# Routing softmax of the second half of the tokens: exponentials taken on GpSimd as a power of e instead of on ScalarE

A Trainium2 kernel in raw Bass, reviewed for correctness before it was run.

## The reference

~~~python
import numpy as np
import jax
import jax.numpy as jnp
def _softmax(x, axis=-1):
    return jax.nn.softmax(x, axis=axis)
def _gelu(x):
    return jax.nn.gelu(x, approximate=True)
def _silu(x):
    return jax.nn.silu(x)
def _sigmoid(x):
    return jax.nn.sigmoid(x)
def _layernorm(x, axis=-1, eps=1e-05):
    m = jnp.mean(x, axis=axis, keepdims=True)
    v = jnp.var(x, axis=axis, keepdims=True)
    return (x - m) / jnp.sqrt(v + eps)
def _scatter_add(tgt, idx, src, axis=0):
    return tgt.at[idx].add(src)
def _segment_sum(src, seg, n):
    return jax.ops.segment_sum(src, seg, n)
kernel_name = 'mk_seq_postln_d1_jaxref_r8_546702'
def setup_inputs(seed: int=0):
    np.random.seed(seed)
    _w = jnp.asarray
    def _L0_attn_setup():
        import jax, jax.numpy as jnp
        import numpy as np
        B, T, E, H, W = (2, 256, 128, 16, 128)
        D = E // H
        SCALE = 1.0 / float(np.sqrt(D))
        def _sliding_window_mask(t, window):
            i = jnp.arange(t)[:, None]
            j = jnp.arange(t)[None, :]
            return (j <= i) & (j >= i - window + 1)
        key = jax.random.key(seed)
        k1, k2, k3 = jax.random.split(key, 3)
        x = jax.random.normal(k1, (B, T, E), dtype=jnp.float32)
        w_qkv = jax.random.normal(k2, (3 * E, E), dtype=jnp.float32) * 0.02
        w_out = jax.random.normal(k3, (E, E), dtype=jnp.float32) * 0.02
        return {'x': x, 'w_qkv': w_qkv, 'w_out': w_out}
    _L0_attn_in = _L0_attn_setup()
    def _L0_ffn_setup():
        import jax, jax.numpy as jnp
        import numpy as np
        D, H, E, K = (128, 128, 8, 2)
        def _moe(x, router_w, w_in, b_in, w_out, b_out):
            B, S, Dm = x.shape
            T = B * S
            x2 = x.reshape(T, Dm)
            logits = x2 @ router_w
            probs = jax.nn.softmax(logits, axis=-1)
            top_p, top_e = jax.lax.top_k(probs, K)
            flat_e = top_e.reshape(-1)
            flat_p = top_p.reshape(-1)
            tok = jnp.repeat(jnp.arange(T), K)
            order = jnp.argsort(flat_e)
            se, sp, st = (flat_e[order], flat_p[order], tok[order])
            xd = x2[st]
            N = xd.shape[0]
            h = jnp.zeros((N, H), x.dtype)
            for e in range(E):
                m = (se == e)[:, None]
                h = h + jnp.where(m, jax.nn.gelu(xd @ w_in[e] + b_in[e]), 0.0)
            y = jnp.zeros((N, Dm), x.dtype)
            for e in range(E):
                m = (se == e)[:, None]
                y = y + jnp.where(m, h @ w_out[e] + b_out[e], 0.0)
            y = y * sp[:, None]
            out = jnp.zeros((T, Dm), x.dtype).at[st].add(y)
            return out.reshape(B, S, Dm)
        key = jax.random.key(seed)
        ks = jax.random.split(key, 5)
        s = lambda k, shape, scale: jax.random.normal(k, shape, dtype=jnp.float32) * scale
        return {'input_batch': s(ks[0], (2, 64, D), 1.0), 'router_w': s(ks[1], (D, E), D ** (-0.5)), 'w_in': s(ks[2], (E, D, H), D ** (-0.5)), 'b_in': jnp.zeros((E, H), jnp.float32), 'w_out': s(ks[3], (E, H, D), H ** (-0.5)), 'b_out': jnp.zeros((E, D), jnp.float32)}
    _L0_ffn_in = _L0_ffn_setup()
    _d = {'L0_attn_x': _L0_attn_in['x'], 'L0_attn_w_qkv': _L0_attn_in['w_qkv'], 'L0_attn_w_out': _L0_attn_in['w_out'], 'L0_ffn_router_w': _L0_ffn_in['router_w'], 'L0_ffn_w_in': _L0_ffn_in['w_in'], 'L0_ffn_b_in': _L0_ffn_in['b_in'], 'L0_ffn_w_out': _L0_ffn_in['w_out'], 'L0_ffn_b_out': _L0_ffn_in['b_out']}
    _x0 = _d['L0_attn_x']
    _d['L0_attn_x'] = jax.random.normal(jax.random.fold_in(jax.random.key(seed), 1), (8, 256, 128), dtype=_x0.dtype)
    del _x0
    return _d
def reference(L0_attn_x, L0_attn_w_qkv, L0_attn_w_out, L0_ffn_router_w, L0_ffn_w_in, L0_ffn_b_in, L0_ffn_w_out, L0_ffn_b_out):
    def _L0_attn_ref(x, w_qkv, w_out):
        import jax, jax.numpy as jnp
        import numpy as np
        B, T, E, H, W = (2, 256, 128, 16, 128)
        D = E // H
        SCALE = 1.0 / float(np.sqrt(D))
        def _sliding_window_mask(t, window):
            i = jnp.arange(t)[:, None]
            j = jnp.arange(t)[None, :]
            return (j <= i) & (j >= i - window + 1)
        b, t, e = x.shape
        qkv = x @ w_qkv.T
        q, k, v = jnp.split(qkv, 3, axis=-1)
        def to_heads(a):
            return a.reshape(b, t, H, D).transpose(0, 2, 1, 3)
        q, k, v = (to_heads(q), to_heads(k), to_heads(v))
        att = jnp.einsum('bhqd,bhkd->bhqk', q, k) * jnp.float32(SCALE)
        allowed = _sliding_window_mask(t, W)
        att = jnp.where(allowed[None, None], att, jnp.float32(-jnp.inf))
        att = jax.nn.softmax(att, axis=-1)
        out = jnp.einsum('bhqk,bhkd->bhqd', att, v)
        out = out.transpose(0, 2, 1, 3).reshape(b, t, e)
        return out @ w_out.T
    def _L0_ffn_ref(input_batch, router_w, w_in, b_in, w_out, b_out):
        import jax, jax.numpy as jnp
        import numpy as np
        D, H, E, K = (128, 128, 8, 2)
        def _moe(x, router_w, w_in, b_in, w_out, b_out):
            B, S, Dm = x.shape
            T = B * S
            x2 = x.reshape(T, Dm)
            logits = x2 @ router_w
            probs = jax.nn.softmax(logits, axis=-1)
            top_p, top_e = jax.lax.top_k(probs, K)
            flat_e = top_e.reshape(-1)
            flat_p = top_p.reshape(-1)
            tok = jnp.repeat(jnp.arange(T), K)
            order = jnp.argsort(flat_e)
            se, sp, st = (flat_e[order], flat_p[order], tok[order])
            xd = x2[st]
            N = xd.shape[0]
            h = jnp.zeros((N, H), x.dtype)
            for e in range(E):
                m = (se == e)[:, None]
                h = h + jnp.where(m, jax.nn.gelu(xd @ w_in[e] + b_in[e]), 0.0)
            y = jnp.zeros((N, Dm), x.dtype)
            for e in range(E):
                m = (se == e)[:, None]
                y = y + jnp.where(m, h @ w_out[e] + b_out[e], 0.0)
            y = y * sp[:, None]
            out = jnp.zeros((T, Dm), x.dtype).at[st].add(y)
            return out.reshape(B, S, Dm)
        return _moe(input_batch, router_w, w_in, b_in, w_out, b_out)
    x = L0_attn_x
    x = _layernorm(x + _L0_attn_ref(x, L0_attn_w_qkv, L0_attn_w_out), axis=-1)
    x = _layernorm(x + _L0_ffn_ref(x, L0_ffn_router_w, L0_ffn_w_in, L0_ffn_b_in, L0_ffn_w_out, L0_ffn_b_out), axis=-1)
    return x
_drawn_inputs = setup_inputs
def setup_inputs(seed=0):
    import zlib
    import numpy as np
    out = dict(_drawn_inputs(seed))
    spreads = {'L0_ffn_b_in': (0.0, 0.28), 'L0_ffn_b_out': (0.0, 0.1)}
    factors = {'L0_attn_w_qkv': 4.406, 'L0_attn_w_out': 3.755}
    for name, (base, spread) in spreads.items():
        noise = np.random.default_rng([zlib.crc32(name.encode()), seed]).standard_normal(out[name].shape)
        drawn = base * np.exp(spread * noise) if base else spread * noise
        out[name] = jnp.asarray(drawn.astype(out[name].dtype))
    for name, factor in factors.items():
        out[name] = (out[name] * factor).astype(out[name].dtype)
    return out
~~~

## The kernel before

This version passed the check below.

Parts that the change does not touch are left out, as marked.

~~~python
import concourse.bass as bass
from concourse import mybir
from contextlib import ExitStack
F32 = mybir.dt.float32
F32R = mybir.dt.float32r
BF16 = mybir.dt.bfloat16
ALU = mybir.AluOpType
ACT = mybir.ActivationFunctionType
X_AXIS = mybir.AxisListType.X
P = 128
B = 8
T = 256
E = 128
H = 16
D = E // H
NX = 8
PARTS = 3
PRODUCTS = ((0, 1), (0, 0), (0, 2), (1, 0), (1, 1), (2, 0))
ROWS = len(PRODUCTS) * D
KROWS = ROWS + PARTS
GB = 32
PAIRS = H // 2
QUADS = H // 4
TILES = B * T // P
CH = 512
CT = CH // P
NCH = B * T // CH
VW = 32
SCALE = 1.0 / float(D) ** 0.5
EPS = 1e-5
LOAD_WARM_UP = 8
WARM_UP = 30
MASKED = -(2.0 ** 100)
TWO_BF16_ONES = 1.0019378662109375
STACKS = 4
TURN_MAX, VALUES, S2, PV = 8, 12, 11, 15
COPY_O, TURN_O, TURN_ATTN, PROJECT_OUT, TURN_X1, LOGITS = 22, 23, 25, 26, 30, 31
PROJECT_QK = -14
LAST_S1, LAST_S2 = 8 * B - 1, 8 * B - 1 + S2
SCORE_JOBS = {0: (False, 0), 1: (True, 0), 2: (True, 2), 4: (False, 4), 5: (True, 4), 6: (True, 6)}
JOBS = 2 * len(SCORE_JOBS)
def batch_at(slot, offset):
    b, r = divmod(slot - offset, 8)
    return b if r == 0 and 0 <= b < B else None
def pair_at(slot):
    n = slot - S2
    return divmod(n, PAIRS) if 0 <= n < B * PAIRS else None
def quad_at(slot):
    n, r = divmod(slot - PV, 2)
    return divmod(n, QUADS) if r == 0 and 0 <= n < B * QUADS else None
def jobs_at(slot):
    b, r = divmod(slot, 8)
    if b >= B or r not in SCORE_JOBS:
        return None
    second, pair = SCORE_JOBS[r]
    return b, second, pair, b * JOBS + 2 * list(SCORE_JOBS).index(r)
def attention_moe(nc, x_t, x, wqkv_t, wout_t, router_w, w_in, b_in_t, w_out, b_out, out):
    scratch = nc.dram_tensor("scratch", [2, 2, ROWS, 2, PAIRS * T], BF16, kind="Internal").ap()
    with ExitStack() as ctx:
        def sb(name, shape, dt=F32):
            return ctx.enter_context(nc.sbuf_tensor(name, shape, dt))
        def sem(name):
            return ctx.enter_context(nc.semaphore(name))
        score_bank = [ctx.enter_context(nc.psum_tensor(f"score_bank{i}", [P, 512], F32)) for i in range(3)]
        st = ctx.enter_context(nc.psum_tensor("st", [P, 2, 512], F32))
        o_bank = ctx.enter_context(nc.psum_tensor("o_bank", [P, 512], F32))
        misc = [ctx.enter_context(nc.psum_tensor(f"misc{i}", [P, 512], F32)) for i in range(2)]
        hid_bank = [score_bank[0][:, :], score_bank[1][:, :]]
        y_bank = [score_bank[2][:, :], st[:, 0, :], st[:, 1, :], o_bank[:, :]]
        gate_bank, bias_bank = misc
        ident = sb("ident", [P, P])
        ident_bf = sb("ident_bf", [P, P], BF16)
        minus_bf = sb("minus_bf", [P, P], BF16)
        edges = sb("edges", [P, 3, 64], BF16)
        idle_rows = sb("idle_rows", [P, CH], BF16)
        half_power = sb("half_power", [P, CT])
        wqkv_sb = sb("wqkv_sb", [P, 3 * E])
        wout_sb = sb("wout_sb", [P, E])
        router_sb = sb("router_sb", [P, NX])
        b_in_sb = sb("b_in_sb", [P, NX])
        b_out_rows = sb("b_out_rows", [PARTS * GB, E])
        b_out_rest = sb("b_out_rest", [PARTS * GB, E])
        b_out_part = sb("b_out_part", [PARTS * GB, E], BF16)
        b_out_stack = sb("b_out_stack", [PARTS * GB, E], BF16)
        w_in_sb = sb("w_in_sb", [P, NX, P])
        w_in_hi = sb("w_in_hi", [P, NX, P], F32R)
        w_in_lo = sb("w_in_lo", [P, NX, P], F32R)
        w_out_sb = sb("w_out_sb", [P, NX, E])
        x_t_sb = sb("x_t_sb", [P, B * T])
        x_sb = sb("x_rows", [P, TILES, E])
        parts = [sb(f"parts{i}", [P, PARTS, 2, T], BF16) for i in range(2)]
        qs = [sb(f"qs{i}", [P, PAIRS, T], BF16) for i in range(STACKS)]
        ks = [sb(f"ks{i}", [P, PAIRS, T], BF16) for i in range(STACKS)]
        v_sb = [sb(f"v{i}", [P, 2, H, VW]) for i in range(2)]
        max_parts = [sb(f"max_parts{i}", [P, 2, 2, PARTS, PAIRS]) for i in range(2)]
        max_t = sb("max_t", [2 * PARTS * PAIRS, T], BF16)
        probs = [sb(f"probs{g}", [P, 3, 4, P]) for g in range(QUADS)]
        o_t = sb("o_t", [P, 2, T])
        inv_sum = sb("inv_sum", [P, 2, H])
        attn = sb("attn", [P, 2, E])
        attn_t = sb("attn_t", [P, T])
        resid = sb("resid", [P, 2, E])
        stats = sb("stats", [P, 2, 6])
        moments = sb("moments", [P, 2, 2])
        var_eps = sb("var_eps", [P, 2])
        rstd = sb("rstd", [P, 2])
        x1 = sb("x1_rows", [P, TILES, E])
        x1_t = sb("x1_t", [P, T])
        x1_hi = sb("x1_hi", [P, B * T], F32R)
        x1_lo = sb("x1_lo", [P, B * T], F32R)
        logits = sb("logits", [P, TILES, NX])
        route = [sb(f"route{i}", [P, TILES, NX]) for i in range(6)]
        row_stat = [sb(f"row_stat{i}", [P, TILES]) for i in range(6)]
        rank_w = sb("rank_w", [P, TILES, NX])
        gate = sb("gate", [P, TILES, NX])
        gate_rest = sb("gate_rest", [P, CT, NX])
        gate_parts = sb("gate_parts", [P, CT, PARTS, GB], BF16)
        gate_t = sb("gate_t", [PARTS * GB, CH], BF16)
        hid = [sb(f"hid{i}", [P, CH]) for i in range(2)]
        stats2 = sb("stats2", [P, CT, 6])
        moments2 = sb("moments2", [P, CT, 2])
        var2 = sb("var2", [P, CT])
        rstd2 = sb("rstd2", [P, CT])
        shift2 = sb("shift2", [P, CT])
        y_sb = sb("y_sb", [P, CT, E])
        qkv_w_loaded, out_w_loaded, moe_w_loaded = sem("qkv_w_loaded"), sem("out_w_loaded"), sem("moe_w_loaded")
        x_t_loaded = [sem(f"x_t_loaded{i}") for i in range(4)]
        x_loaded = sem("x_loaded")
        base_ready, consts_ready, half_ready = sem("base_ready"), sem("consts_ready"), sem("half_ready")
        idle_zeroed, ones_ready = sem("idle_zeroed"), sem("ones_ready")
        v_zeroed, v_ones = sem("v_zeroed"), sem("v_ones")
        qk_projected, v_projected = sem("qk_projected"), sem("v_projected")
        part_top, part_rest, part_mid, part_low = sem("part_top"), sem("part_rest"), sem("part_mid"), sem("part_low")
        scratch_written = [sem(f"scratch_written{i}") for i in range(2)]
        stacked = [sem(f"stacked{i}") for i in range(STACKS)]
        max_stacked = [sem(f"max_stacked{i}") for i in range(STACKS)]
        v_padded = sem("v_padded")
        scores_ready, maxima = sem("scores_ready"), sem("maxima")
        max_rested, max_split = sem("max_rested"), sem("max_split")
        max_turned, max_copied = sem("max_turned"), sem("max_copied")
        st_ready, exp_done, masked, pv_done = sem("st_ready"), sem("exp_done"), sem("masked"), sem("pv_done")
        o_copied, o_turned, sums_inverted, normed = sem("o_copied"), sem("o_turned"), sem("sums_inverted"), sem("normed")
        attn_turned, attn_copied, projected = sem("attn_turned"), sem("attn_copied"), sem("projected")
        resid_done, stats_done, moments_done = sem("resid_done"), sem("stats_done"), sem("moments_done")
        eps_added, rstd_done, x1_done = sem("eps_added"), sem("rstd_done"), sem("x1_done")
        x1_turned, x1_copied, x1_hi_done, x1_lo_done = sem("x1_turned"), sem("x1_copied"), sem("x1_hi_done"), sem("x1_lo_done")
        logits_ready, logits_copied = sem("logits_ready"), sem("logits_copied")
        w_hi_done, w_lo_done = sem("w_hi_done"), sem("w_lo_done")
        routing, route_shifted, route_exp, gate_done = sem("routing"), sem("route_shifted"), sem("route_exp"), sem("gate_done")
        rank_ready = sem("rank_ready")
        b_out_loaded = sem("b_out_loaded")
        b_out_zeroed, b_out_steps, gate_pad, gate_split = sem("b_out_zeroed"), sem("b_out_steps"), sem("gate_pad"), sem("gate_split")
        gate_turned, gate_copied, bias_ready = sem("gate_turned"), sem("gate_copied"), sem("bias_ready")
        hid_ready, gelu_done, y_ready, y_added = sem("hid_ready"), sem("gelu_done"), sem("y_ready"), sem("y_added")
        bias_added, stats2_done, moments2_done = sem("bias_added"), sem("stats2_done"), sem("moments2_done")
# ... lines 156 to 159 left out
        EARLY, LATE = slice(0, TILES // 2), slice(TILES // 2, TILES)
# ... lines 161 to 170 left out
                sp.dma_start(bass.AP(scratch.tensor, at, [[T, P], [step * E * T, len(places)], [1, T]]),
                             parts[b % 2][:, part, operand, :].unsqueeze(1).to_broadcast([P, len(places), T])).then_inc(scratch_written[b % 2], 16)
            def write_parts(b):
                if b >= 2:
                    sp.wait_ge(stacked[(b - 2) % STACKS], 64 * ((b - 2) // STACKS + 1))
                sp.wait_ge(part_top, b + 1)
                copies(b, 0, 0)
                copies(b, 1, 0)
                sp.wait_ge(part_mid, b + 1)
                copies(b, 0, 1)
                copies(b, 1, 1)
                sp.wait_ge(part_low, b + 1)
                q_at, k_at = PRODUCTS.index((2, 0)), len(PRODUCTS) + PRODUCTS.index((0, 2))
                at = scratch.offset + (b % 2 * 2 * len(PRODUCTS) + q_at) * E * T
                sp.dma_start(bass.AP(scratch.tensor, at, [[T, P], [(k_at - q_at) * E * T, 2], [1, T]]),
                             parts[b % 2][:, 2, :, :]).then_inc(scratch_written[b % 2], 16)
            def stack(b):
                sp.wait_ge(scratch_written[b % 2], 80 * (b // 2 + 1))
                if b >= STACKS:
                    sp.wait_ge(st_ready, PAIRS * (b - STACKS + 1))
                for i, operand in enumerate((qs, ks)):
                    for r in range(2):
                        sp.dma_start(operand[b % STACKS][64 * r:64 * r + ROWS, :, :],
                                     scratch[b % 2, i, :, r, :].rearrange("a (n t) -> a n t", n=PAIRS)).then_inc(stacked[b % STACKS], 16)
            def stack_max(b):
                sp.wait_ge(max_copied, b + 1)
                for r in range(2):
                    sp.dma_start(qs[b % STACKS][64 * r + ROWS:64 * r + KROWS, :, :],
                                 max_t[r * PARTS * PAIRS:(r + 1) * PARTS * PAIRS, :]).then_inc(max_stacked[b % STACKS], 16)
            sp.dma_start(wqkv_sb[:, :], wqkv_t).then_inc(qkv_w_loaded, 16)
            sp.dma_start(x_t_sb[:, 0:T], x_t[:, 0:T]).then_inc(x_t_loaded[0], 16)
            sp.dma_start(x_t_sb[:, T:2 * T], x_t[:, T:2 * T]).then_inc(x_t_loaded[1], 16)
            sp.dma_start(x_t_sb[:, 2 * T:4 * T], x_t[:, 2 * T:4 * T]).then_inc(x_t_loaded[2], 16)
            sp.wait_ge(b_out_zeroed, 1)
            for i in range(PARTS):
                sp.dma_start(b_out_rows[i * GB:i * GB + PARTS * NX, :],
                             bass.AP(b_out.tensor, b_out.offset, [[0, PARTS], [E, NX], [1, E]])).then_inc(b_out_loaded, 16)
            write_parts(0)
            sp.wait_ge(ones_ready, 1)
            stack(0)
            write_parts(1)
            sp.wait_ge(ones_ready, 2)
            stack(1)
            sp.dma_start(x_t_sb[:, 4 * T:B * T], x_t[:, 4 * T:B * T]).then_inc(x_t_loaded[3], 16)
            sp.dma_start(wout_sb[:, :], wout_t).then_inc(out_w_loaded, 16)
            sp.dma_start(router_sb[:, :], router_w).then_inc(moe_w_loaded, 16)
            sp.dma_start(b_in_sb[:, :], b_in_t).then_inc(moe_w_loaded, 16)
            sp.dma_start(x_sb[:, :, :], x.rearrange("(n p) e -> p n e", p=P)).then_inc(x_loaded, 16)
            sp.wait_ge(ones_ready, STACKS)
            for slot in range(LAST_S1 + 2):
                b = batch_at(slot, TURN_MAX)
                if b is not None:
                    stack_max(b)
                b = batch_at(slot, PROJECT_QK + 2)
                if b is not None:
                    write_parts(b)
                b = batch_at(slot, PROJECT_QK + 3)
                if b is not None:
                    stack(b)
                if slot == 3:
                    sp.dma_start(w_in_sb[:, :, :], w_in.rearrange("e d h -> d e h")).then_inc(moe_w_loaded, 16)
                    sp.dma_start(w_out_sb[:, :, :], w_out.rearrange("e h d -> h e d")).then_inc(moe_w_loaded, 16)
            for c in range(NCH):
                for half in range(2):
                    sp.wait_ge(y_normed, c * CT + 2 * half + 2)
                    at = c * CH + half * (CH // 2)
                    sp.dma_start(out[at:at + CH // 2, :].rearrange("(n p) e -> p n e", p=P),
                                 y_sb[:, 2 * half:2 * half + 2, :]).then_inc(stored[half], 16)
            for half in range(2):
                sp.wait_ge(stored[half], NCH * 16)
        @block.gpsimd
        def _(pool):
            pool.memset(b_out_rows[:, :], 0.0).then_inc(b_out_zeroed, 1)
            for m in (ident, ident_bf, minus_bf):
                pool.memset(m[:, :], 0.0).then_inc(base_ready, 1)
            pool.memset(edges[:, 0:2, :], 0.0).then_inc(base_ready, 1)
            pool.memset(edges[:, 2, :], MASKED).then_inc(base_ready, 1)
            pool.memset(half_power[:, :], -0.5).then_inc(half_ready, 1)
            pool.wait_ge(base_ready, 5)
            for m, one in ((minus_bf, -1.0), (ident_bf, 1.0)):
                pool.affine_select(out=m[:, :], in_=m[:, :], compare_op=ALU.not_equal, fill=one, base=0,
                                   pattern=[[-1, P]], channel_multiplier=1).then_inc(consts_ready, 1)
            for lo in (0, 64):
                pool.wait_ge(consts_ready, 2 + lo // 32)
                before, after = edges[lo:lo + 64, 0, :], edges[lo:lo + 64, 1, :]
                pool.affine_select(out=before, in_=before, compare_op=ALU.is_gt, fill=MASKED, base=0,
                                   pattern=[[1, 64]], channel_multiplier=-1).then_inc(consts_ready, 1)
                pool.affine_select(out=after, in_=after, compare_op=ALU.is_ge, fill=MASKED, base=0,
                                   pattern=[[-1, 64]], channel_multiplier=1).then_inc(consts_ready, 1)
            pool.wait_ge(consts_ready, 6)
            pool.affine_select(out=ident[:, :], in_=ident[:, :], compare_op=ALU.not_equal, fill=1.0, base=0,
                               pattern=[[-1, P]], channel_multiplier=1).then_inc(consts_ready, 1)
            for par in range(2):
                pool.memset(v_sb[par][:, :, :, :], 0.0).then_inc(v_zeroed, 1)
            pool.wait_ge(v_zeroed, 2)
            for par in range(2):
                for kt in range(2):
                    for s in range(2):
                        ones = v_sb[par][:, kt, :, :].rearrange("p (t s j) c -> p t s j c", t=2, s=2)[:, :, s, :, (D + 1) * s + D]
                        pool.memset(ones, 1.0).then_inc(v_ones, 1)
            for e in range(NX):
                pool.memset(rank_w[:, :, e:e + 1], float(NX - e)).then_inc(rank_ready, 1)
            pool.memset(gate_parts[:, :, :, :], 0.0).then_inc(gate_pad, 1)
            def stack_b_out():
                pool.wait_ge(b_out_loaded, 16 * PARTS)
                pool.tensor_copy(b_out_part[:, :], b_out_rows[:, :]).then_inc(b_out_steps, 1)
                pool.wait_ge(b_out_steps, 1)
                pool.tensor_tensor(b_out_rest[:, :], b_out_rows[:, :], b_out_part[:, :], ALU.subtract).then_inc(b_out_steps, 1)
                pool.tensor_copy(b_out_stack[0:GB, :], b_out_rows[0:GB, :]).then_inc(b_out_steps, 1)
                pool.wait_ge(b_out_steps, 3)
                pool.tensor_copy(b_out_part[:, :], b_out_rest[:, :]).then_inc(b_out_steps, 1)
                pool.wait_ge(b_out_steps, 4)
                pool.tensor_copy(b_out_stack[GB:2 * GB, :], b_out_rest[GB:2 * GB, :]).then_inc(b_out_steps, 1)
                pool.wait_ge(b_out_steps, 5)
                pool.tensor_tensor(b_out_stack[2 * GB:3 * GB, :], b_out_rest[2 * GB:3 * GB, :], b_out_part[2 * GB:3 * GB, :],
                                   ALU.subtract).then_inc(b_out_steps, 1)
                pool.wait_ge(b_out_steps, 6)
            def split_gates(c):
                def block(a):
                    return gate_parts[:, :, :, a * NX:(a + 1) * NX]
                def thrice(ap):
                    return ap.unsqueeze(2).to_broadcast([P, CT, PARTS, NX])
                own = gate[:, c * CT:(c + 1) * CT, :]
                pool.wait_ge(gate_done, 1 + c // 2)
                if c:
                    pool.wait_ge(gate_turned, c)
                pool.tensor_copy(block(0), thrice(own)).then_inc(gate_split, 1)
                pool.wait_ge(gate_split, c * 4 + 1)
                pool.tensor_tensor(gate_rest[:, :, :], own, gate_parts[:, :, 0, 0:NX], ALU.subtract).then_inc(gate_split, 1)
                pool.wait_ge(gate_split, c * 4 + 2)
                pool.tensor_copy(block(1), thrice(gate_rest[:, :, :])).then_inc(gate_split, 1)
                pool.wait_ge(gate_split, c * 4 + 3)
                pool.tensor_tensor(block(2), thrice(gate_rest[:, :, :]), block(1), ALU.subtract).then_inc(gate_split, 1)
            def first_deviation(b):
                pool.wait_ge(moments_done, 2 * b + 2)
                if b:
                    pool.wait_ge(x1_done, 2 * b)
                pool.tensor_scalar(var_eps[:, :], moments[:, :, 1], EPS, None, ALU.add).then_inc(eps_added, 1)
                pool.wait_ge(eps_added, b + 1)
                pool.tensor_tensor(rstd[:, :], var_eps[:, :], half_power[:, 0:2], ALU.pow).then_inc(rstd_done, 1)
            def mask_probs(b, g):
                pool.wait_ge(exp_done, PAIRS * b + 2 * g + 2)
                own, other = probs[g][:, 0:3:2, :, :], probs[g][:, 1, :, :]
                pool.affine_select(out=own, in_=own, compare_op=ALU.is_ge, fill=0.0, base=0,
                                   pattern=[[0, 2], [0, 4], [1, P]], channel_multiplier=-1).then_inc(masked, 1)
                pool.affine_select(out=other, in_=other, compare_op=ALU.is_gt, fill=0.0, base=0,
                                   pattern=[[0, 4], [-1, P]], channel_multiplier=1).then_inc(masked, 1)
            stack_b_out()
            pool.wait_ge(half_ready, 1)
            for slot in range(LAST_S2 + 2):
                b = batch_at(slot, PROJECT_OUT + 1)
                if b is not None:
                    first_deviation(b)
                n = quad_at(slot + PV - S2 - 2)
                if n is not None:
                    mask_probs(*n)
            pool.wait_ge(gate_pad, 1)
            split_gates(0)
            first_deviation(B - 1)
            def second_deviation(c):
                for half in range(2):
                    two = slice(2 * half, 2 * half + 2)
                    pool.wait_ge(moments2_done, c * CT + 2 * half + 2)
                    pool.tensor_scalar(var2[:, two], moments2[:, two, 1], EPS, None, ALU.add).then_inc(eps2_added, 1)
                    pool.wait_ge(eps2_added, c * 2 + half + 1)
                    pool.tensor_tensor(rstd2[:, two], var2[:, two], half_power[:, two], ALU.pow).then_inc(rstd2_done, 1)
            for c in range(NCH):
                if c + 1 < NCH:
                    split_gates(c + 1)
                second_deviation(c)
        @block.scalar
        def _(act):
            def exponentials(b, p):
                g = p // 2
                if p % 2 == 0 and b:
                    act.wait_ge(pv_done, QUADS * (b - 1) + g + 1)
                act.wait_ge(st_ready, PAIRS * b + p + 1)
                two = slice(2 * (p % 2), 2 * (p % 2) + 2)
                nc.scalar.activation(probs[g][:, :, two, :].rearrange("p k j c -> p j k c"),
                                     st[:, :, 0:3 * P].rearrange("p j (k c) -> p j k c", k=3), ACT.Exp, scale=SCALE).then_inc(exp_done, 1)
            def take_top(b):
                act.wait_ge(qk_projected, b + 1)
                if b >= 2:
                    act.wait_ge(scratch_written[b % 2], 80 * (b // 2))
                nc.scalar.activation(parts[b % 2][:, 0, :, :], projection_bank(b)[:, :].rearrange("p (a t) -> p a t", a=2), ACT.Copy).then_inc(part_top, 1)
            def take_middle(b):
                act.wait_ge(part_rest, b + 1)
                nc.scalar.activation(parts[b % 2][:, 1, :, :], projection_bank(b)[:, :].rearrange("p (a t) -> p a t", a=2), ACT.Copy).then_inc(part_mid, 1)
            def copy_max(b):
                act.wait_ge(max_turned, b + 1)
                if b:
                    act.wait_ge(max_stacked[(b - 1) % STACKS], 32 * ((b - 1) // STACKS + 1))
                nc.scalar.activation(max_t[:, :], misc[0][0:2 * PARTS * PAIRS, :].bitcast(BF16)[:, 0:T], ACT.Copy).then_inc(max_copied, 1)
            def pad_v(b):
                act.wait_ge(v_projected, b + 1)
                if b >= 2:
                    act.wait_ge(pv_done, QUADS * (b - 1))
                else:
                    act.wait_ge(v_ones, 8)
                for kt in range(2):
                    for s in range(2):
                        dst = v_sb[b % 2][:, kt, :, (D + 1) * s:(D + 1) * s + D].rearrange("p (t s j) c -> p t s j c", t=2, s=2)[:, :, s, :, :]
                        src = misc[1][:, kt * E:(kt + 1) * E].rearrange("p (t s j c) -> p t s j c", t=2, s=2, j=4)[:, :, s, :, :]
                        nc.scalar.activation(dst, src, ACT.Copy).then_inc(v_padded, 1)
            def copy_output(b):
                act.wait_ge(pv_done, QUADS * (b + 1))
                if b:
                    act.wait_ge(o_turned, b)
                nc.scalar.activation(o_t[:, :, :], o_bank[:, :].rearrange("p (t q) -> p t q", t=2), ACT.Copy).then_inc(o_copied, 1)
            def copy_attention(b):
                act.wait_ge(attn_turned, b + 1)
                if b:
                    act.wait_ge(projected, b)
                nc.scalar.activation(attn_t[:, :], misc[0][:, 0:T], ACT.Copy).then_inc(attn_copied, 1)
            def copy_x1(b):
                act.wait_ge(x1_turned, b + 1)
                if b:
                    act.wait_ge(x1_lo_done, b)
                    act.wait_ge(logits_ready, b)
                nc.scalar.activation(x1_t[:, :], misc[0][:, 0:T], ACT.Copy).then_inc(x1_copied, 1)
            def copy_logits(b):
                act.wait_ge(logits_ready, b + 1)
                nc.scalar.activation(logits[:, 2 * b:2 * b + 2, :],
                                     misc[0][:, 0:2 * NX].rearrange("p (n e) -> p n e", n=2), ACT.Copy).then_inc(logits_copied, 1)
            def route_exponentials(tiles, k):
                act.wait_ge(route_shifted, k)
                nc.scalar.activation(route[1][:, tiles, :], route[0][:, tiles, :], ACT.Exp).then_inc(route_exp, 1)
            for b in range(2):
                take_top(b)
                take_middle(b)
            for slot in range(LAST_S2 + 1):
                n = pair_at(slot)
                if n is not None:
                    exponentials(*n)
                for offset, piece in ((TURN_MAX, copy_max), (TURN_ATTN, copy_attention), (PROJECT_QK, take_top), (PROJECT_QK + 1, take_middle),
                                      (VALUES, pad_v), (COPY_O, copy_output), (TURN_X1, copy_x1), (LOGITS, copy_logits)):
                    b = batch_at(slot, offset)
                    if b is not None:
                        piece(b)
                if slot == LAST_S1 + 3:
                    route_exponentials(EARLY, 1)
            def gelu(c, e):
                n = c * NX + e
                act.wait_ge(hid_ready, n + 1)
                if n >= 2:
                    act.wait_ge(y_ready, n - 1)
                nc.scalar.activation(hid[e % 2][:, :], hid_bank[e % 2], ACT.Gelu_apprx_tanh,
                                     bias=b_in_sb[:, e:e + 1]).then_inc(gelu_done, 1)
            def copy_gates(c):
                act.wait_ge(gate_turned, c + 1)
                if c:
                    act.wait_ge(bias_ready, c)
                nc.scalar.activation(gate_t[:, :], gate_bank[0:PARTS * GB, :].bitcast(BF16)[:, 0:CH], ACT.Copy).then_inc(gate_copied, 1)
            def second_norm(c, n):
                if n == 0:
                    act.wait_ge(shift2_ready, c + 1)
                if n % 2 == 0 and c:
                    act.wait_ge(stored[n // 2], c * 16)
                nc.scalar.activation(y_sb[:, n, :], x1[:, c * CT + n, :], ACT.Identity, bias=shift2[:, n:n + 1], scale=rstd2[:, n:n + 1]).then_inc(y_normed, 1)
            gelu(0, 0)
            gelu(0, 1)
            copy_output(B - 1)
            gelu(0, 2)
            copy_x1(B - 2)
            gelu(0, 3)
            copy_logits(B - 2)
            gelu(0, 4)
            copy_attention(B - 1)
            gelu(0, 5)
            gelu(0, 6)
            copy_gates(0)
            gelu(0, 7)
            for e in range(NX):
                gelu(1, e)
                if e == 1:
                    copy_x1(B - 1)
                if e == 2:
                    copy_logits(B - 1)
                if e == 4:
                    route_exponentials(LATE, 2)
                if e == 5:
                    copy_gates(1)
                if e >= 4:
                    second_norm(0, e - 4)
            for c in range(2, NCH):
                for e in range(NX):
                    gelu(c, e)
                    if e == 5:
                        copy_gates(c)
                    if e >= 4:
                        second_norm(c - 1, e - 4)
        @block.vector
        def _(dve):
            links = 0
            def link(ins, meanwhile=None):
                nonlocal links
                links += 1
                ins.then_inc(routing, 1)
                if meanwhile:
                    meanwhile()
                dve.wait_ge(routing, links)
            def route_shift(tiles, last):
                wide = row_stat[0][:, tiles].unsqueeze(2).to_broadcast([P, TILES // 2, NX])
                dve.wait_ge(logits_copied, last + 1)
                link(nc.vector.tensor_reduce(row_stat[0][:, tiles], logits[:, tiles, :], X_AXIS, ALU.max))
                nc.vector.tensor_tensor(route[0][:, tiles, :], logits[:, tiles, :], wide, ALU.subtract).then_inc(route_shifted, 1)
            def choose(tiles, k, stage, meanwhile=None):
                def wide(ap):
                    return ap[:, tiles].unsqueeze(2).to_broadcast([P, TILES // 2, NX])
                def first_largest(p, one_hot):
                    r4 = route[4][:, tiles, :]
                    link(nc.vector.tensor_reduce(row_stat[3][:, tiles], p, X_AXIS, ALU.max), meanwhile)
                    link(nc.vector.tensor_tensor(r4, p, wide(row_stat[3]), ALU.is_equal), meanwhile)
                    link(nc.vector.tensor_tensor(r4, r4, rank_w[:, tiles, :], ALU.mult), meanwhile)
                    link(nc.vector.tensor_reduce(row_stat[4][:, tiles], r4, X_AXIS, ALU.max), meanwhile)
                    link(nc.vector.tensor_tensor(one_hot, r4, wide(row_stat[4]), ALU.is_equal), meanwhile)
                prob, first, rest_p, second = (route[i][:, tiles, :] for i in (0, 2, 3, 5))
                if stage == 0:
                    dve.wait_ge(route_exp, k)
                    dve.wait_ge(rank_ready, NX)
                    link(nc.vector.tensor_reduce(row_stat[1][:, tiles], route[1][:, tiles, :], X_AXIS, ALU.add), meanwhile)
                    link(nc.vector.reciprocal(row_stat[2][:, tiles], row_stat[1][:, tiles]), meanwhile)
                    link(nc.vector.tensor_tensor(prob, route[1][:, tiles, :], wide(row_stat[2]), ALU.mult), meanwhile)
                if stage == 1:
                    first_largest(prob, first)
                if stage == 2:
                    link(nc.vector.scalar_tensor_tensor(rest_p, first, -2.0, prob, ALU.mult, ALU.add), meanwhile)
                    first_largest(rest_p, second)
                if stage == 3:
                    link(nc.vector.tensor_tensor(second, second, first, ALU.add), meanwhile)
                    nc.vector.tensor_tensor(gate[:, tiles, :], second, prob, ALU.mult).then_inc(gate_done, 1)
                    dve.wait_ge(gate_done, k)
            def take_low(b):
                p = parts[b % 2]
                dve.wait_ge(part_mid, b + 1)
                nc.vector.tensor_tensor(p[:, 2, :, :], projection_bank(b)[:, :].rearrange("p (a t) -> p a t", a=2), p[:, 1, :, :],
                                        ALU.subtract).then_inc(part_low, 1)
            def take_maxima(b, second, pair, job):
                top = max_parts[b % 2][:, :, :, 0, :]
                if job % JOBS == 0 and b >= 2:
                    dve.wait_ge(max_turned, b - 1)
                for r in range(2):
                    dve.wait_ge(scores_ready, job + r + 1)
                    bank = score_bank[(job + r) % 3]
                    if second:
                        nc.vector.tensor_reduce(top[:, 1, r, pair:pair + 2], bank[:, 0:384].rearrange("p (h c) -> p h c", h=2),
                                                X_AXIS, ALU.max, negate=True).then_inc(maxima, 1)
                    else:
                        nc.vector.tensor_reduce(top[:, 0, r, pair:pair + 4], bank[:, :].rearrange("p (h c) -> p h c", h=4),
                                                X_AXIS, ALU.max, negate=True).then_inc(maxima, 1)
            def split_max(b):
                part = max_parts[b % 2]
                upper = upper_half(part[:, :, :, :, :])
                dve.wait_ge(maxima, JOBS * (b + 1))
                nc.vector.tensor_tensor(part[:, :, :, 1, :], part[:, :, :, 0, :], upper[:, :, :, 0, :], ALU.subtract).then_inc(max_rested, 1)
                dve.wait_ge(max_rested, b + 1)
                nc.vector.tensor_tensor(part[:, :, :, 2, :], part[:, :, :, 1, :], upper[:, :, :, 1, :], ALU.subtract).then_inc(max_split, 1)
            def normalise(b):
# ... lines 529 to 685 left out
            add_expert(1, 1)
            route_shift(LATE, B - 1)
            add_expert(1, 2)
            add_expert(1, 3)
            shares = iter([(e, n) for e in range(4, NX - 2) for n in range(CT)])
            for stage in range(4):
                choose(LATE, 2, stage, lambda: stage < 2 and add_tile(1, *next(shares)))
            for e, n in shares:
                add_tile(1, e, n)
# ... lines 695 to 990 left out
_OUT = (B, T, E)
def kernel(L0_attn_x, L0_attn_w_qkv, L0_attn_w_out, L0_ffn_router_w, L0_ffn_w_in, L0_ffn_b_in, L0_ffn_w_out, L0_ffn_b_out):
# ... lines 993 to 1015 left out
    args = [nc.dram_tensor(name, a.shape, F32, kind="ExternalInput").ap() for name, a in arrays.items()]
    args.append(nc.dram_tensor("out", (B * T, E), F32, kind="ExternalOutput").ap())
# ... lines 1018 to 1021 left out
~~~

## The change

The late half of the router's exponentials moves off ScalarE, so the gelu stretch of chunk 1 is no longer broken by an Exp and the activation-table switches around it. GpSimd computes `e ** shifted_logit` with an elementwise `ALU.pow` against a constant tile `euler`, filled once at the start. It waits for the late `route_shifted` and raises the same `route_exp` that VectorE already waits for. The early half stays on ScalarE, where Exp is still in use for attention.

~~~diff
--- before.py
+++ after.py
@@ -27,8 +27,9 @@
 NCH = B * T // CH
 VW = 32
 SCALE = 1.0 / float(D) ** 0.5
 EPS = 1e-5
+EULER = 2.718281828459045
 LOAD_WARM_UP = 8
 WARM_UP = 30
 MASKED = -(2.0 ** 100)
 TWO_BF16_ONES = 1.0019378662109375
@@ -73,8 +74,9 @@
         minus_bf = sb("minus_bf", [P, P], BF16)
         edges = sb("edges", [P, 3, 64], BF16)
         idle_rows = sb("idle_rows", [P, CH], BF16)
         half_power = sb("half_power", [P, CT])
+        euler = sb("euler", [P, TILES // 2, NX])
         wqkv_sb = sb("wqkv_sb", [P, 3 * E])
         wout_sb = sb("wout_sb", [P, E])
         router_sb = sb("router_sb", [P, NX])
         b_in_sb = sb("b_in_sb", [P, NX])
@@ -245,8 +247,9 @@
                 pool.memset(m[:, :], 0.0).then_inc(base_ready, 1)
             pool.memset(edges[:, 0:2, :], 0.0).then_inc(base_ready, 1)
             pool.memset(edges[:, 2, :], MASKED).then_inc(base_ready, 1)
             pool.memset(half_power[:, :], -0.5).then_inc(half_ready, 1)
+            pool.memset(euler[:, :, :], EULER).then_inc(half_ready, 1)
             pool.wait_ge(base_ready, 5)
             for m, one in ((minus_bf, -1.0), (ident_bf, 1.0)):
                 pool.affine_select(out=m[:, :], in_=m[:, :], compare_op=ALU.not_equal, fill=one, base=0,
                                    pattern=[[-1, P]], channel_multiplier=1).then_inc(consts_ready, 1)
@@ -315,9 +318,9 @@
                                    pattern=[[0, 2], [0, 4], [1, P]], channel_multiplier=-1).then_inc(masked, 1)
                 pool.affine_select(out=other, in_=other, compare_op=ALU.is_gt, fill=0.0, base=0,
                                    pattern=[[0, 4], [-1, P]], channel_multiplier=1).then_inc(masked, 1)
             stack_b_out()
-            pool.wait_ge(half_ready, 1)
+            pool.wait_ge(half_ready, 2)
             for slot in range(LAST_S2 + 2):
                 b = batch_at(slot, PROJECT_OUT + 1)
                 if b is not None:
                     first_deviation(b)
@@ -326,8 +329,10 @@
                     mask_probs(*n)
             pool.wait_ge(gate_pad, 1)
             split_gates(0)
             first_deviation(B - 1)
+            pool.wait_ge(route_shifted, 2)
+            pool.tensor_tensor(route[1][:, LATE, :], euler[:, :, :], route[0][:, LATE, :], ALU.pow).then_inc(route_exp, 1)
             def second_deviation(c):
                 for half in range(2):
                     two = slice(2 * half, 2 * half + 2)
                     pool.wait_ge(moments2_done, c * CT + 2 * half + 2)
@@ -445,10 +450,8 @@
                 if e == 1:
                     copy_x1(B - 1)
                 if e == 2:
                     copy_logits(B - 1)
-                if e == 4:
-                    route_exponentials(LATE, 2)
                 if e == 5:
                     copy_gates(1)
                 if e >= 4:
                     second_norm(0, e - 4)
~~~

## The check

The check is the build for the chip, then a run in the instruction-level simulator with its race detector on. The run must end, and the outputs must be finite and agree with the reference within bounds. The ways it can end:

A. it passes
B. a data race: two accesses to the same memory (SBUF, PSUM or DRAM) that nothing orders, a PSUM bank conflict among them
C. a semaphore race: a wait that different increments can meet, or an increment or clear that is not ordered with a wait and can change what the wait sees
D. deadlock or hang: instructions wait on each other for ever, whether the build finds the cycle, the simulator stops, or the run times out
E. NaN or inf turns up in an output or on the way
F. wrong values: finite, but they differ from the reference by more than the check allows
G. a read of memory that was never written or still holds another tile's data, or an access out of bounds
H. the build refuses the kernel: no space, an operand or instruction that the hardware rules do not allow, or a check of the builder such as low-precision accumulation
I. the chip stops the program with an error

## The review, before the run

**Queue order on GpSimd (highest risk).** After `first_deviation(B - 1)`, GpSimd now stops at `pool.wait_ge(route_shifted, 2)`. Everything later in its in-order program stands behind that wait: `split_gates(1)`, then `second_deviation(0)`, the only producer of `rstd2_done` for chunk 0.

The second `route_shifted` increment comes from VectorE's `route_shift(LATE, B - 1)`, placed after `add_expert(1, 1)`. The question is whether VectorE needs chunk 0's `rstd2` before that point.

ScalarE gives a bound:
- After `gelu(1, 4)` it runs `second_norm(0, 0)`, which does `act.wait_ge(shift2_ready, c + 1)`.
- That stands before `gelu(1, 5)`, so expert 5 of chunk 1 cannot be produced until chunk 0's `shift2` exists.
- VectorE consumes expert 5 with `add_tile(1, 5, 0)`, the fifth of the eight `shares`, inside stage 1 of `choose(LATE, 2, ...)`.
- GpSimd, ScalarE and SP, as far as shown, never raise `shift2_ready`, so VectorE must write `shift2` before that tile.

The visible VectorE text between `add_expert(1, 1)` and that tile is `route_shift`, `add_expert(1, 2)`, `add_expert(1, 3)` and `choose`. None of these lines computes `shift2`, nor does the body of `choose` or `route_shift`. Unless it is hidden inside `add_expert` or `add_tile`, the chunk 0 shift precedes `add_expert(1, 1)`, hence precedes `route_shift(LATE)`.

The shift needs `rstd2`, so VectorE would wait for both chunk 0 increments of `rstd2_done`. GpSimd would wait for `route_shifted` 2 before making them, and VectorE could not reach the instruction that raises it. The old code had no such edge: ScalarE held the LATE wait and GpSimd went straight to `second_deviation(0)`. This is the place that deserves the least trust; the deciding VectorE lines are not shown.

**`split_gates(1)` behind the same wait.** It feeds the gate turn that `copy_gates(1)` takes after `gelu(1, 5)`. The gate bank is `misc[0]`, also used by the last logits, so that turn naturally follows `copy_logits(B - 1)`. No separate cycle is seen here.

**`route_exp`, now raised by two engines.** ScalarE raises it to 1 for EARLY and GpSimd to 2 for LATE. GpSimd's increment follows `split_gates(0)`, which waits `gate_done` 1. VectorE raises that only after its own wait on `route_exp` 1. The second increment therefore cannot meet the first wait, and the first is already in before the second. Safe.

**`route_shifted`.** VectorE raises it twice; ScalarE waits for 1 and GpSimd for 2. Counts agree.

**`half_ready`.** Two GpSimd memsets raise it to 2, and `pool.wait_ge(half_ready, 2)` covers both `half_power` and `euler`. Safe.

**`route[0]` and `route[1]`.** GpSimd reads `route[0][:, LATE, :]` after `route_shifted` 2. VectorE overwrites it as `prob` only after `dve.wait_ge(route_exp, k)` with k = 2. `route[1]` LATE has one writer, and its reader stands behind the same wait. EARLY uses disjoint columns. No race.

**Shapes, space and dtypes.** `euler` is [128, 8, 8], the shape of the LATE slice, and costs 256 bytes per partition. Everything is fp32 in SBUF, so GpSimd touches no PSUM. `tensor_tensor` with `ALU.pow` on GpSimd is already used in `first_deviation`.

**Numerics.** Shifted logits are at most 0, the base is positive, and each row's maximum gives 1. The sum is therefore at least 1, with no overflow or NaN. Replacing the Exp table by a power of e should stay within the bounds.

**ScalarE.** Removing `route_exponentials(LATE, 2)` leaves all its other counts unchanged.

Chances: A 22%, B 1%, C 2%, D 71%, E 0.5%, F 1.5%, G 0.5%, H 1%, I 0.5%.
Forecast: D

## The result

The version deadlocked.

~~~text
DeadlockException: Deadlock detected!
simulate(): machine quiescent with 24 timeline(s) still parked — deadlock:
  core 0 I-1567: parked on SemWait { wait: SyncWait { sync_type: semaphore, id: 184, ant_name: Some("rstd2_done"), wait_mode: sem_ge_imm, wait_value: Some(2), wait_reg: None }, receive_overhead_ns: 7 }
  core 0 I-1569: parked on DeviceAcquire { device: Engine { engine: DVE, component: WAIT_STAGE }, role: OTHER, parts: DeviceParts { mask: 65535, mode: 0 } }
  core 0 I-1571: parked on DeviceAcquire { device: Engine { engine: DVE, component: WAIT_STAGE }, role: OTHER, parts: DeviceParts { mask: 65535, mode: 0 } }
  core 0 I-1573: parked on DeviceAcquire { device: Engine { engine: DVE, component: WAIT_STAGE }, role: OTHER, parts: DeviceParts { mask: 65535, mode: 0 } }
  core 0 I-209: parked on SemWait { wait: SyncWait { sync_type: semaphore, id: 185, ant_name: Some("y_normed"), wait_mode: sem_ge_imm, wait_value: Some(2), wait_reg: None }, receive_overhead_ns: 0 }
  core 0 I-4007: parked on DeviceAcquire { device: Engine { engine: PE, component: WAIT_STAGE }, role: OTHER, parts: DeviceParts { mask: 65535, mode: 0 } }
  core 0 I-4007: parked on SemWait { wait: SyncWait { sync_type: semaphore, id: 172, ant_name: Some("gate_split"), wait_mode: sem_ge_imm, wait_value: Some(8), wait_reg: None }, receive_overhead_ns: 29 }
  core 0 I-4008: parked on DeviceAcquire { device: Engine { engine: PE, component: WAIT_STAGE }, role: OTHER, parts: DeviceParts { mask: 65535, mode: 0 } }
  core 0 I-4009: parked on DeviceAcquire { device: Engine { engine: PE, component: WAIT_STAGE }, role: OTHER, parts: DeviceParts { mask: 65535, mode: 0 } }
  core 0 I-4010: parked on DeviceAcquire { device: Engine { engine: PE, component: WAIT_STAGE }, role: OTHER, parts: DeviceParts { mask: 65535, mode: 0 } }
  core 0 I-4012: parked on DeviceAcquire { device: Engine { engine: PE, component: WAIT_STAGE }, role: OTHER, parts: DeviceParts { mask: 65535, mode: 0 } }
  core 0 I-4013: parked on DeviceAcquire { device: Engine { engine: PE, component: WAIT_STAGE }, role: OTHER, parts: DeviceParts { mask: 65535, mode: 0 } }
  core 0 I-4014: parked on DeviceAcquire { device: Engine { engine: PE, component: WAIT_STAGE }, role: OTHER, parts: DeviceParts { mask: 65535, mode: 0 } }
  core 0 I-4016: parked on DeviceAcquire { device: Engine { engine: PE, component: WAIT_STAGE }, role: OTHER, parts: DeviceParts { mask: 65535, mode: 0 } }
[cut]
~~~

## The repair

A later version passed the same check. Against the failing version:

~~~diff
--- before.py
+++ after.py
@@ -324,31 +324,32 @@
                 b = batch_at(slot, PROJECT_OUT + 1)
                 if b is not None:
                     first_deviation(b)
                 n = quad_at(slot + PV - S2 - 2)
                 if n is not None:
                     mask_probs(*n)
             pool.wait_ge(gate_pad, 1)
             split_gates(0)
             first_deviation(B - 1)
-            pool.wait_ge(route_shifted, 2)
-            pool.tensor_tensor(route[1][:, LATE, :], euler[:, :, :], route[0][:, LATE, :], ALU.pow).then_inc(route_exp, 1)
             def second_deviation(c):
                 for half in range(2):
                     two = slice(2 * half, 2 * half + 2)
                     pool.wait_ge(moments2_done, c * CT + 2 * half + 2)
                     pool.tensor_scalar(var2[:, two], moments2[:, two, 1], EPS, None, ALU.add).then_inc(eps2_added, 1)
                     pool.wait_ge(eps2_added, c * 2 + half + 1)
                     pool.tensor_tensor(rstd2[:, two], var2[:, two], half_power[:, two], ALU.pow).then_inc(rstd2_done, 1)
             for c in range(NCH):
                 if c + 1 < NCH:
                     split_gates(c + 1)
                 second_deviation(c)
+                if c == 0:
+                    pool.wait_ge(route_shifted, 2)
+                    pool.tensor_tensor(route[1][:, LATE, :], euler[:, :, :], route[0][:, LATE, :], ALU.pow).then_inc(route_exp, 1)
         @block.scalar
         def _(act):
             def exponentials(b, p):
                 g = p // 2
                 if p % 2 == 0 and b:
                     act.wait_ge(pv_done, QUADS * (b - 1) + g + 1)
                 act.wait_ge(st_ready, PAIRS * b + p + 1)
                 two = slice(2 * (p % 2), 2 * (p % 2) + 2)
                 nc.scalar.activation(probs[g][:, :, two, :].rearrange("p k j c -> p j k c"),
~~~

## Which parts matter

Each of these was run through the same check:

- only the part of the repair at lines 333 to 334 (from `pool.wait_ge(route_shifted, 2)`) of the failing version: deadlocked, as before
- only the part of the repair at lines 346 to 346 (from `@block.scalar`) of the failing version: deadlocked, as before

## Why

**The fault.** The change put two lines into GpSimd's program between `first_deviation(B - 1)` and the final chunk loop:

`pool.wait_ge(route_shifted, 2)`
`pool.tensor_tensor(route[1][:, LATE, :], euler[:, :, :], route[0][:, LATE, :], ALU.pow).then_inc(route_exp, 1)`

**Code order on each engine.**
- GpSimd: the wait for `route_shifted` 2, then `split_gates(1)`, then `second_deviation(0)`. The last makes chunk 0's two increments of `rstd2_done`.
- VectorE: a wait for `rstd2_done` at 2, then `route_shift(LATE, B - 1)`, which raises `route_shifted` for the second time. The first of these stands in lines left out. Its place follows from the run: had the late shift come before it, GpSimd's wait would have been met.

**The cycle.** VectorE waits for `rstd2_done` 2, held by GpSimd. GpSimd waits for `route_shifted` 2, held by VectorE. `route_shifted` stands at 1 from EARLY, and neither engine can go on.

**The tool's lines agree.**
- I-1567 is parked on `rstd2_done` with `wait_value: Some(2)`, the count that chunk 0's two halves make.
- Each `split_gates` raises `gate_split` four times, so the PE wait for `gate_split` at 8 needs `split_gates(1)` complete. It stands behind GpSimd's wait.
- I-209 is parked on `y_normed` at 2. This is SP's first output wait, `c * CT + 2 * half + 2` with both at zero. It is a consequence: `second_norm(0, 0)` needs `shift2_ready`.

**The repair.** It moves the same two lines below `second_deviation(0)`, under `if c == 0:`. GpSimd then delivers chunk 0's `rstd2` before it asks for the late shift, so the cycle is gone. This is a cure, not a silenced check.

The new place is also early enough. `split_gates(1)` waits for `gate_done` at 1 + 1 // 2 = 1, so it does not need the late gates. `split_gates(2)` waits for `gate_done` 2, which needs `route_exp` 2, so the power must precede it. Placing it after `split_gates(2)` would close another cycle (not run).

**What the runs of parts decide.** Both halves of the move are needed.
- Adding the late copy alone leaves the early wait in place, and it deadlocked.
- Deleting the early lines alone also deadlocked. By the code, nothing then makes the second `route_exp` increment that `choose(LATE, 2, ...)` waits for. The wait at which that run stopped is not printed.

`EULER`, the `euler` tile, its memset, `half_ready` at 2 and the removal of `route_exponentials(LATE, 2)` from ScalarE stay in the repaired version, which passed, and needed no change.

**Not settled.** The list is cut, so GpSimd's own parked wait is not seen. The PE's order is left out, but its gate turn for chunk 1 must follow the last logits: ScalarE reads both from column 0 of `misc[0]`, the logits after `gelu(1, 2)` and the gates after `gelu(1, 5)`, so an earlier turn would have been overwritten in the version that passed. A second cycle through `logits_copied` would need the wait for `gate_split` 8 to stand ahead of the last logits, well before the turn it guards; the lines shown do not print its place.

## On a chip

Yes: each engine runs its own instruction stream and meets the others only through semaphores, so the same two waits would hold for ever and the execute would time out. This rests on the code and on the Trainium skill's page "Debugging Trainium Hangs", which names an unsatisfiable set of semaphore waits as a cause of kernel hangs. It was not run on a chip.

## The review in hindsight

The review was right, in letter and in cause. It named the cycle before the run: "VectorE would wait for both chunk 0 increments of `rstd2_done`. GpSimd would wait for `route_shifted` 2 before making them".

The deciding step was to list what stood behind the new wait in GpSimd's program, and then to bound an unseen VectorE line from visible ScalarE code. `second_norm(0, 0)` waits for `shift2_ready` before `gelu(1, 5)`, and `add_tile(1, 5, 0)` falls inside `choose(LATE, ...)`. With no shift computed in the visible lines between, it had to come before `route_shift(LATE, B - 1)`, unless it was hidden inside `add_expert` or `add_tile`, a reservation the review made. I-1567, parked on `rstd2_done` at 2, confirms that placement.

On `split_gates(1)` the review argued from the shared `misc[0]` bank that the gate turn "naturally follows `copy_logits(B - 1)`", and saw no separate cycle. The order of the turn after the last logits holds by the code: ScalarE copies the last logits before chunk 1's gates, from overlapping columns of that bank. The PE is parked on `gate_split` 8, which fits that reading, since `split_gates(1)` stands behind GpSimd's wait; the PE program itself is left out.

## What to carry to other kernels

When work moves to another engine, its wait moves too, and everything later in that engine's in-order program now stands behind it. List what the new host produces after the wait, and check that the engine which must satisfy the wait needs none of it first, directly or through another engine. Matching increments against waits is not enough: here the counts agreed and only the order was wrong. A moved wait has a latest place as well, before the first later step on the host that depends on its result, directly or through another engine.
